# A change to a kernel

A Trainium2 kernel in raw Bass. Each change is traced through the code before it is run; then its result is given, and at the end why.

## The inputs

The reference program's inputs, by name, type and shape:

~~~text
x: float32 [8, 512, 256]
ctx_1024: float32 [8, 512, 256]
L0_attn_ln1_w: float32 [256]
L0_attn_ln1_b: float32 [256]
L0_attn_Wq: float32 [256, 256]
L0_attn_Wk: float32 [256, 256]
L0_attn_Wv: float32 [256, 256]
L0_attn_Wg: float32 [256, 256]
L0_attn_Wgk1: float32 [256, 16]
L0_attn_Wgk2: float32 [16, 256]
L0_attn_bgk2: float32 [256]
L0_attn_rms_w: float32 [64]
L0_attn_Wo: float32 [256, 256]
L0_attn_ln2_w: float32 [256]
L0_attn_ln2_b: float32 [256]
L0_attn_W1: float32 [256, 768]
L0_attn_b1: float32 [768]
L0_attn_W2: float32 [768, 256]
L0_attn_b2: float32 [256]
L0_xattn_wq_w: float32 [256, 256]
L0_xattn_wq_b: float32 [256]
L0_xattn_wk_w: float32 [256, 256]
L0_xattn_wk_b: float32 [256]
L0_xattn_wv_w: float32 [256, 256]
L0_xattn_wv_b: float32 [256]
L0_xattn_wo_w: float32 [256, 256]
L0_xattn_wo_b: float32 [256]
L0_ffn_gate_w: float32 [9, 256]
L0_ffn_dyn_gate_w: float32 [8, 128, 256]
L0_ffn_dyn_up_w: float32 [8, 128, 256]
L0_ffn_dyn_down_w: float32 [8, 256, 128]
L0_ffn_sh_gate_w: float32 [1, 512, 256]
L0_ffn_sh_up_w: float32 [1, 512, 256]
L0_ffn_sh_down_w: float32 [1, 256, 512]
L1_attn_norm_w: float32 [256]
L1_attn_in_proj_w: float32 [1288, 256]
L1_attn_conv_w: float32 [512, 4]
L1_attn_conv_b: float32 [512]
L1_attn_A_log: float32 [8]
L1_attn_D: float32 [8]
L1_attn_dt_bias: float32 [8]
L1_attn_out_proj_w: float32 [256, 512]
L1_xattn_T_field: float32 [32, 32, 16, 16]
L1_xattn_Wq_w: float32 [256, 256]
L1_xattn_Wq_b: float32 [256]
L1_xattn_Wo_w: float32 [256, 256]
L1_xattn_Wo_b: float32 [256]
L1_xattn_proj_w: float32 [24, 64]
L1_xattn_proj_b: float32 [24]
L1_xattn_geo_w: float32 [4]
L1_xattn_temperature: float32 []
L1_ffn_w_gate: int32 [768, 256]
L1_ffn_w_up: int32 [768, 256]
L1_ffn_w_down: int32 [256, 768]
~~~

## The kernel

This version passes the check below. Parts that the changes do not touch are left out, as marked.

~~~python
from contextlib import ExitStack
import concourse.bass as bass
from concourse import mybir
F32 = mybir.dt.float32
F32R = mybir.dt.float32r
I32 = mybir.dt.int32
U32 = mybir.dt.uint32
ALU = mybir.AluOpType
ACT = mybir.ActivationFunctionType
AX = mybir.AxisListType.X
PI = 3.141592653589793
TURN_HI = 6.28125
TURN_LO = 2 * PI - TURN_HI
ROUND = 12582912.0
P = 128
B, T, D = 8, 512, 256
NT = T // P
DC = D // P
GH = 4
XH = 16
XQ = XH // 4
NE, TOPK, CAP, TOP_P, JITTER = 8, 4, 640, 0.75, 0.1
SHF = 4
MH, MN = 8, 128
# ... lines 25 to 34 left out
def flat(v):
    return v.rearrange("p a n -> p (a n)")
# ... lines 37 to 62 left out
class Stage:
# ... lines 64 to 67 left out
        self.turn = dict.fromkeys(self.rings, 0)
        self.ring_sems, self.alone = self, "(none)"
    def go_on(self, before):
        self.rings, self.turn, self.ring_sems = before.rings, before.turn, before
    def sb(self, name, shape, dt=F32):
        return self.ctx.enter_context(self.nc.sbuf_tensor(f"{self.label}_{name}", [P] + shape, dt))
    def sem(self, name):
        if name not in self.sems:
            self.sems[name] = self.pool.take(f"{self.label}_{name}", name.startswith(self.alone))
        return self.sems[name]
    def claim(self, name, ring="short"):
        n, i = divmod(self.turn[ring], len(self.rings[ring]))
        self.turn[ring] += 1
        self.place[name] = (ring, i, n)
        if n:
            self.nc.tensor.wait_ge(self.emptying(name), n)
        return self.region(name)
    def region(self, name):
        ring, i, _ = self.place[name]
        return self.rings[ring][i]
    def filling(self, name):
        return self.ring_sems.sem("psum_full_{}{}".format(*self.place[name]))
    def emptying(self, name):
        return self.ring_sems.sem("psum_free_{}{}".format(*self.place[name]))
    def full(self, name):
        return self.filling(name), self.place[name][2] + 1
    def emptied(self, name):
        return self.emptying(name), self.place[name][2] + 1
# ... lines 96 to 103 left out
def feature_major(st, name, w, col, rhs, tiles=2, m=P, kc=DC):
    o = st.claim(name)
    for i in range(tiles):
        for c in range(kc):
            last = st.nc.tensor.matmul(o[0:m, i, :], w[:, c, col + i * P:col + i * P + m], rhs[:, c, :],
                                       start=c == 0, stop=c == kc - 1)
    last.then_inc(st.filling(name), 1)
def token_major(st, name, lhs, w, kc=DC, base=0):
    o = flat(st.claim(name)[:])
    for t in range(NT):
        for c in range(kc):
            last = st.nc.tensor.matmul(o[:, t * D:t * D + D], lhs[:, base + c, t * P:t * P + P], w[:, base + c, :],
                                       start=c == 0, stop=c == kc - 1)
    last.then_inc(st.filling(name), 1)
class Norm:
    def __init__(self, st, s):
        self.st, self.s = st, s
        self.stats = st.sb(f"stats{s}", [NT, 6])
        self.mv = st.sb(f"mv{s}", [NT, 2])
        self.rstd = st.sb(f"rstd{s}", [NT])
        self.var = st.sb(f"var{s}", [NT])
        self.asked = self.given = 0
    def vector(self, dve, nth, src, dst, ready, rms=False):
        self.moments(dve, nth, src, rms)
        self.apply(dve, src, dst, rms).then_inc(self.st.sem(ready), 1)
    def moments(self, dve, nth, src, rms=False):
        nc, st, s = self.st.nc, self.st, self.s
        self.asked += 1
        for t in range(NT):
            last = nc.vector.bn_stats(self.stats[:, t, :], src[:, t, :])
        last.then_inc(st.sem("dve_step"), 1)
        dve.wait_ge(st.sem("dve_step"), nth())
        for t in range(NT):
            last = nc.vector.bn_aggr(self.mv[:, t, :], self.stats[:, t, :])
        last.then_inc(st.sem("dve_step"), 1)
        dve.wait_ge(st.sem("dve_step"), nth())
        var = self.mv[:, :, 1]
        if rms:
            nc.vector.tensor_tensor(self.var[:], self.mv[:, :, 0], self.mv[:, :, 0], ALU.mult).then_inc(
                st.sem("dve_step"), 1)
            dve.wait_ge(st.sem("dve_step"), nth())
            nc.vector.tensor_tensor(self.var[:], self.var[:], var, ALU.add).then_inc(st.sem(f"var{s}"), 1)
        else:
            nc.vector.tensor_copy(self.var[:], var).then_inc(st.sem(f"var{s}"), 1)
    def apply(self, dve, src, dst, rms=False):
        nc, st, s = self.st.nc, self.st, self.s
# ... lines 150 to 158 left out
        nc, st, s = self.st.nc, self.st, self.s
# ... lines 160 to 168 left out
def features(a, b):
# ... lines 170 to 173 left out
def copy_xT(st, act, name, xT, w=None, bias=None):
# ... lines 175 to 183 left out
def gla_layer(nc, A, K, psum, x_in, x_out, weights, SLOTS):
    weights, = weights
    with ExitStack() as ctx:
        st = Stage(nc, ctx, "gla", psum, K["sems"])
        ident, tri = K["ident"], K["tri"]
        wq, wk, wv, wg, wo, wgk1, wgk2, w1, w2 = (weights[n] for n in
# ... lines 190 to 195 left out
            Z["xT"] = st.sb(f"xT{s}", [DC, T])
# ... lines 197 to 266 left out
        with nc.Block() as block:
# ... lines 268 to 281 left out
                        feature_major(st, f"low{b}", wgk1, 0, Z["xT"], tiles=1, m=LOW)
# ... lines 283 to 371 left out
                        sp.wait_ge(st.sem("x_out"), b + 1)
# ... lines 373 to 440 left out
            def _(dve):
# ... lines 442 to 445 left out
                def step(ins):
                    ins.then_inc(st.sem("dve_step"), 1)
                    dve.wait_ge(st.sem("dve_step"), nth())
                for region in psum:
                    V.memset(region[:], 0.0).then_inc(st.sem("cleared"), 1)
                for what, b, i in work:
# ... lines 452 to 513 left out
                    elif what == "dh":
                        dve.wait_ge(*st.full(f"dh{b}_{i}"))
                        o, Hs, eT = st.region(f"dh{b}_{i}"), Z["Hs"], Z["eT"]
                        for c in range(DC):
                            for r in (0, 64):
                                src, dst = o[r:r + 64, 0, c * P + r:c * P + r + 64], Hs[r:r + 64, i, c, r:r + 64]
# ... lines 520 to 573 left out
                        norms["last"].apply(dve, Z["res"], Z["res"]).then_inc(st.sem("x_out"), 1)
            @block.gpsimd
            def _(pool):
                G = nc.gpsimd
# ... lines 578 to 608 left out
def xattn_layer(nc, A, K, psum, x_in, x_out, weights, SLOTS):
    weights, = weights
    with ExitStack() as ctx:
        st = Stage(nc, ctx, "xattn", psum, K["sems"], {"short": psum[0:REGIONS], "pv": [psum[REGIONS][:, 0, :]],
                                                       "rows": [psum[REGIONS][:, 1, :]]})
        ident = K["ident"]
        wq, wk, wv, wo = (weights[n] for n in ("xwq", "xwk", "xwv", "xwo"))
        XS, RING, STEPS, LEAD = 3, 5, 2 * NT, 16
        EL, QUADS = STEPS * XQ, B * XQ
        LAST = B * EL
        xs = [st.sb(f"x{i}", [NT, D]) for i in range(XS)]
        ctxTs = [st.sb(f"ctxT{i}", [DC, T]) for i in range(2)]
        xT = st.sb("xT", [DC, T])
# ... lines 622 to 627 left out
        recip = st.sb("recip", [NT, 4])
        q_bias, out_bias, v_bias = st.sb("q_bias", [DC]), st.sb("out_bias", [D]), o_T[:, :, 0:P]
        row = st.sb("row", [T], F32R)
        norm = Norm(st, 0)
        def ring(n):
# ... lines 633 to 646 left out
        with nc.Block() as block:
# ... lines 648 to 748 left out
                    sp.dma_start(ctxTs[b % 2][:], features(A["ctxT"], b)).then_inc(st.sem(f"ctx_in{b % 2}"), 16)
# ... lines 750 to 790 left out
                        sp.wait_ge(st.sem("x_out"), b + 1)
# ... lines 792 to 798 left out
            def _(act):
# ... lines 800 to 810 left out
                def high(name, dst, bias, b):
# ... lines 812 to 818 left out
                    last.then_inc(st.sem("high"), 1)
# ... lines 820 to 888 left out
                    dve.wait_ge(st.sem("high"), count)
# ... lines 890 to 930 left out
                        norm.apply(dve, xs[b % XS], xs[b % XS]).then_inc(st.sem("x_out"), 1)
# ... lines 932 to 944 left out
def moe_layer(nc, A, K, psum, x_in, x_out, weights, SLOTS):
    with ExitStack() as both, ExitStack() as ctx:
        weights, next_weights = weights
        banks = [psum[REGIONS][:, i, :] for i in range(2)]
        st = Stage(nc, ctx, "moe", psum, K["sems"], {"short": psum[0:REGIONS], "bank": banks})
        st.alone = ("added", "finished", "gathered")
# ... lines 951 to 954 left out
        sums = nc.dram_tensor("moe_sums", (B * T + CAP, D), F32, kind="Internal").ap()
        xs, xT = both.enter_context(nc.sbuf_tensor("rows_kept", [P, B, NT, D], F32)), st.sb("xT", [B, DC, T])
# ... lines 957 to 979 left out
        after = mamba_program(nc, both, A, K, psum, xs, x_out, next_weights, st)
# ... lines 981 to 1037 left out
        with nc.Block() as block:
# ... lines 1039 to 1154 left out
            def _(sp):
# ... lines 1156 to 1159 left out
                for n in range((B * T + CAP) // T + 1):
                    part = sums[n * T:min(n * T + T, B * T + CAP), :].rearrange("(t p) d -> p t d", p=P)
# ... lines 1162 to 1205 left out
                        last.then_inc(st.sem("x_out"), 1)
# ... lines 1207 to 1222 left out
            def _(dve):
# ... lines 1224 to 1226 left out
                def step(ins):
                    ins.then_inc(st.sem("dve_step"), 1)
                    dve.wait_ge(st.sem("dve_step"), nth())
                def tile(i):
                    return r[:, i, :, 0:NE]
                def spread(i, n=NE):
# ... lines 1233 to 1346 left out
                for what, b, i in work:
# ... lines 1348 to 1411 left out
                    elif what == "apply":
                        norm = norms[b % 2]
                        dve.wait_ge(st.sem(f"rstd{b % 2}"), b // 2 + 1)
                        if b >= 2:
                            dve.wait_ge(st.sem("x_out"), b - 1)
# ... lines 1417 to 1419 left out
            def _(pool):
                G = nc.gpsimd
# ... lines 1422 to 1465 left out
                            pool.wait_ge(st.sem("x_out"), b - 1)
                        norms[b % 2].gpsimd(pool, nth, K["neg_half"], 1e-5)
        st.zero_sems()
def mamba_program(nc, ctx, A, K, psum, xs, x_out, weights, before):
    st = Stage(nc, ctx, "mamba", psum, K["sems"])
# ... lines 1471 to 1475 left out
    normed, xT = st.sb("normed", [NT, D]), st.sb("xT", [DC, T])
# ... lines 1477 to 1484 left out
    sums = nc.dram_tensor("mamba_cs", (B, MH * T), F32, kind="Internal").ap()
# ... lines 1486 to 1537 left out
    mm, tr = nc.tensor.matmul, nc.tensor.transpose
# ... lines 1539 to 1636 left out
            sp.wait_ge(st.sem("x_out"), b + 1)
# ... lines 1638 to 1641 left out
    A_, act_nth = nc.scalar.activation, counter()
# ... lines 1643 to 1712 left out
            last.then_inc(st.sem("x_out"), 1)
    V = nc.vector
    TT, TS, STT = V.tensor_tensor, V.tensor_scalar, V.scalar_tensor_tensor
    dve_nth = counter()
    def vector(dve, what, b, i):
        def step(ins):
            ins.then_inc(st.sem("dve_step"), 1)
            dve.wait_ge(st.sem("dve_step"), dve_nth())
# ... lines 1721 to 1725 left out
            dve.wait_ge(before.sem("x_out"), b + 1)
# ... lines 1727 to 1791 left out
        elif what == "add":
# ... lines 1793 to 1800 left out
            else:
                if b:
                    dve.wait_ge(*st.full(f"y{b - 1}_1"))
                ins = V.tensor_copy(states[:, 0, :], o[:])
            ins.then_inc(st.emptying(f"add{b}_{i}"), 1)
        elif what == "masked":
# ... lines 1807 to 1809 left out
            TT(intra[:, two, :], intra[:, two, :], times(flat(Z["cbm"]), 2), ALU.mult).then_inc(
# ... lines 1811 to 1828 left out
        elif what == "out":
            dve.wait_ge(*st.full(f"out{b}"))
            STT(flat(x), flat(x), 2.0, flat(st.region(f"out{b}")[:]), ALU.mult, ALU.add).then_inc(
# ... lines 1832 to 1837 left out
        elif what == "last":
            dve.wait_ge(st.sem("rstdlast"), b + 1)
            if b:
                dve.wait_ge(st.sem("x_out"), b)
            STT(shift[:], last_norm.mv[:, :, 0], -1.0, last_norm.rstd[:], ALU.mult, ALU.mult).then_inc(
                st.sem("shifts"), 1)
    pool_nth = counter()
    def gpsimd(pool, what, b, i):
# ... lines 1846 to 1849 left out
        elif what == "last" and i == 0:
            if b:
                pool.wait_ge(st.sem("x_out"), b)
            last_norm.gpsimd(pool, pool_nth, K["neg_half"], 1e-5)
    after = Program(work, tensor, sync, scalar, vector, gpsimd)
    after.stored = (st.sem("stored"), 16 * B)
    return after
def psi_layer(nc, A, K, psum, x_in, x_out, weights, SLOTS):
    weights, = weights
    with ExitStack() as ctx:
        st = Stage(nc, ctx, "psi", psum, K["sems"], {"short": psum[0:REGIONS], "pv": [psum[REGIONS][:, i, :]
                                                                                      for i in range(2)]})
        ident = K["ident"]
        wq, wo = weights["pWq"], weights["pWo"]
        G2, GQ, XS, FW = 2 * NT * GH, NT * GH, 4, 81
        xs = [st.sb(f"x{i}", [NT, D]) for i in range(XS)]
        ctxv = st.sb("ctxv", [NT, D])
        ctxT, featT = st.sb("ctxT", [DC, T]), st.sb("featT", [DC, T])
        scale, recipT = st.sb("scale", [DC, T]), st.sb("recipT", [P])
        proj, proj_b = st.sb("proj", [DC, 24 * GH]), st.sb("proj_b", [24 * GH])
        gen = st.sb("gen", [G2, 24])
# ... lines 1871 to 1873 left out
        QT = prods[:, 0, :, :, :].rearrange("p g d n -> p (g d n)").rearrange("p (c n) -> p c n", c=DC)
# ... lines 1875 to 1877 left out
        feat = st.sb("feat", [G2, FW])
        tQ, tK, tL = st.sb("tQ", [GQ, 2, 64], F32R), st.sb("tK", [GQ, 2, 64], F32R), st.sb("tL", [GQ, 64], F32R)
        tS = st.sb("tS", [G2, 64], F32R)
        fA, fL = st.sb("fA", [GH, 2, T], F32R), st.sb("fL", [GH, T], F32R)
        fQ, fK = st.sb("fQ", [2, T], F32R), st.sb("fK", [GH, T], F32R)
        wedge, pTs = st.sb("wedge", [2, T]), [st.sb(f"pT{i}", [NT, T]) for i in range(2)]
        scores = K["rooms"][0][:, 1024:1024 + GQ * T].rearrange("p (i n) -> p i n", i=GQ)
        low, sums, recip = st.sb("low", [2, GQ]), st.sb("sums", [2, GQ]), st.sb("recip", [GQ])
        geo, sign, unsign, neg_g2 = st.sb("geo", [4]), st.sb("sign", [1]), st.sb("unsign", [1]), st.sb("neg_g2", [1])
        g_sq, g_eps = st.sb("g_sq", [1]), st.sb("g_eps", [1])
        half = K["rooms"][0][:, 1024 + GQ * T:1024 + GQ * T + G2]
        norm = Norm(st, 0)
        TURNS = (("wide", 0), ("rest", 0), ("narrow", 0), ("wide", 1), ("wide", 2), ("rest", 1), ("wide", 3))
        NEEDS = {0: (0, 1, 2), 1: (3,), 2: (4, 5), 3: (6,)}
# ... lines 1892 to 1958 stand in the diff
            @block.tensor
            def _(pe):
                mm, tr = nc.tensor.matmul, nc.tensor.transpose
                for what, b, i in work:
                    if what == "xT":
# ... lines 1964 to 1985 stand in the diff
                        o = st.claim(f"fT{b}_{i}")
                        kind, n = TURNS[i]
                        for a in range(2):
                            for t in range(NT):
                                g = t * GH + (n if kind == "wide" else 2 * n)
                                if kind == "wide":
                                    src = (tK if a else tQ)[:, g, :, :]
                                elif kind == "rest":
                                    src = tS[:, g:g + 2, :] if a else tL[:, g:g + 2, :]
                                else:
                                    src = tS[:, GQ + g + 2 * a:GQ + g + 2 * a + 2, :]
                                last = tr(o[:, a, t * P:t * P + P], flat(src).bitcast(F32), ident[:])
                        last.then_inc(st.filling(f"fT{b}_{i}"), 1)
                    elif what == "score" and i < GQ:
                        h, t = divmod(i, NT)
                        if t == 0:
                            for k in NEEDS[h]:
                                pe.wait_ge(*st.emptied(f"fT{b}_{k}"))
# ... lines 2004 to 2006 left out
                        mm(o[:, 0, :], q, fL[:, h, :], start=False, stop=True)
                        mm(o[:, 1, :], fQ[:, h // 2, t * P:t * P + P], fK[:, h, :], start=True, stop=True).then_inc(
                            st.filling(f"s{b}_{i}"), 1)
                    elif what == "turn":
                        h, k = divmod(i, 2)
                        pe.wait_ge(st.sem("exped"), GH * b + h + 1)
                        o = st.claim(f"pT{b}_{h}_{k}")
                        for a in range(2):
                            j = 2 * k + a
                            for t in range(NT):
                                last = tr(o[:, a, t * P:t * P + P],
# ... lines 2018 to 2035 stand in the diff
                    elif what == "spread":
                        pe.wait_ge(*st.emptied(f"sums{b}"))
                        o = st.claim(f"spread{b}")
                        for c in range(DC):
                            for t in range(NT):
                                for r in range(2):
                                    k = NT * (2 * c + r) + t
                                    last = mm(o[64 * r:64 * r + 64, c, t * P:t * P + P],
                                              ident[0:GQ, k:k + 1].to_broadcast([GQ, 64]), recipT[0:GQ, :],
# ... lines 2045 to 2053 stand in the diff
                    if b >= XS:
                        sp.wait_ge(st.sem("stored"), 16 * (b - XS + 1))
                    sp.dma_start(xs[b % XS][:], tokens(x_in, b)).then_inc(st.sem(f"x_in{b % XS}"), 16)
                def load_ctxT(b):
                    if b:
                        sp.wait_ge(*st.full(f"gen{b - 1}"))
                    sp.dma_start(ctxT[:], features(A["ctxT"], b)).then_inc(st.sem("ctxT_in"), 16)
                def load_ctxv(b):
                    if b:
                        sp.wait_ge(*st.full(f"pv{b - 1}_{DC - 1}"))
# ... lines 2064 to 2067 left out
                with nc.allow_non_contiguous_dma("small arrays, once"):
                    for h in range(GH):
                        sp.dma_start(proj[64 * (h % 2):64 * (h % 2) + 64, h // 2, 24 * h:24 * h + 24],
                                     A["proj_w"]).then_inc(st.sem("proj_in"), 16)
                        sp.dma_start(proj_b[:, 24 * h:24 * h + 24],
                                     A["proj_b"].rearrange("(a n) -> a n", a=1).broadcast_to([P, 24])).then_inc(
                                         st.sem("proj_in"), 16)
# ... lines 2075 to 2080 left out
                for what, b, i in work:
                    if what == "angles" and i == 3 and b + 1 < B:
                        load_ctxT(b + 1)
                    elif what == "score" and i == 11 and b:
                        load_ctxv(b)
                    elif what == "norm":
                        sp.wait_ge(st.sem("x_out"), b + 1)
                        sp.dma_start(tokens(x_out, b), xs[b % XS][:]).then_inc(st.sem("stored"), 16)
                        if b + XS < B:
                            load_x(b + XS)
                sp.wait_ge(st.sem("stored"), 16 * B)
            @block.scalar
            def _(act):
                A_ = nc.scalar.activation
                for what, b, i in work:
                    if what == "xT":
                        act.wait_ge(*st.full(f"xT{b}"))
                        if b:
                            act.wait_ge(*st.full(f"Q{b - 1}"))
# ... lines 2100 to 2106 stand in the diff
                            act.wait_ge(st.sem("paired"), b)
                        o = st.region(f"Q{b}")
                        for c in range(DC):
                            last = A_(QT[:, c, :], o[:, c, :], ACT.Identity, bias=K["pWq_b"][:, c:c + 1])
                        last.then_inc(st.emptying(f"Q{b}"), 1)
                    elif what == "growth":
                        act.wait_ge(st.sem("theta"), b + 1)
                        A_(growth[:], gen[:, :, 16:24], ACT.Exp).then_inc(st.sem("exp_theta"), 1)
# ... lines 2115 to 2121 stand in the diff
                        o = st.region(f"fT{b}_{i}")
# ... lines 2123 to 2135 stand in the diff
                        if i >= 2:
                            act.wait_ge(*st.emptied(f"s{b}_{i - 2}"))
                        A_(wedge[:, i % 2, :], st.region(f"s{b}_{i}")[:, 0, :], ACT.Relu).then_inc(
                            st.sem("wedge_in"), 1)
                        act.wait_ge(st.sem("wedge_in"), GQ * b + i + 1)
                        A_(wedge[:, i % 2, :], wedge[:, i % 2, :], ACT.Sqrt, scale=g_sq[:], bias=g_eps[:]).then_inc(
                            st.sem("wedge_root"), 1)
                    elif what == "exp":
                        act.wait_ge(*st.emptied(f"s{b}_{NT * i + NT - 1}"))
                        for k in range(NT * i, NT * i + NT):
                            last = A_(scores[:, k, :], scores[:, k, :], ACT.Exp, scale=-1.0,
                                      bias=low[:, b % 2, k:k + 1], accum_out=sums[:, b % 2, k:k + 1])
                        last.then_inc(st.sem("exped"), 1)
                    elif what == "turn" and i >= 4:
                        h, k = divmod(i, 2)
                        act.wait_ge(*st.full(f"pT{b}_{h}_{k}"))
                        act.wait_ge(*st.full(f"pv{b}_0"))
                        A_(pTs[h % 2][:, 2 * k:2 * k + 2, :], st.region(f"pT{b}_{h}_{k}")[:], ACT.Copy).then_inc(
                            st.emptying(f"pT{b}_{h}_{k}"), 1)
                    elif what == "sums":
                        act.wait_ge(*st.full(f"sums{b}"))
                        if b:
                            act.wait_ge(*st.full(f"spread{b - 1}"))
                        A_(recipT[0:GQ, :], st.region(f"sums{b}")[0:GQ, 0, 0:P], ACT.Copy).then_inc(
                            st.emptying(f"sums{b}"), 1)
                    elif what == "spread":
                        act.wait_ge(*st.full(f"spread{b}"))
                        if b:
                            for c in range(DC):
                                act.wait_ge(*st.emptied(f"pv{b - 1}_{c}"))
                        A_(scale[:], st.region(f"spread{b}")[:], ACT.Copy).then_inc(st.emptying(f"spread{b}"), 1)
            @block.vector
            def _(dve):
# ... lines 2169 to 2171 left out
                qg, kg = slice(0, GQ), slice(GQ, G2)
                re, im = z[:, 0, :, 0:8], z[:, 1, :, 0:8]
                theta = gen[:, :, 16:24]
                turn = [turns[:, a, :].rearrange("p (g n) -> p g n", g=G2) for a in range(2)]
# ... lines 2176 to 2178 left out
                def step(ins):
                    ins.then_inc(st.sem("dve_step"), 1)
                    dve.wait_ge(st.sem("dve_step"), nth())
# ... lines 2182 to 2195 left out
                def features_of(b, i):
# ... lines 2197 to 2219 left out
                    elif i == 4:
                        TT(feat[:, :, 36:64], flat_pairs(0), flat_pairs(1), ALU.subtract).then_inc(st.sem("paired"), 1)
                    elif i == 5:
                        V.tensor_copy(feat[:, qg, 64:72], re[:, qg, :])
                        V.tensor_copy(feat[:, qg, 72:80], im[:, qg, :])
                        TS(tmp[:, qg, :], re[:, kg, :], geo[:, 1:2], None, ALU.mult)
                        step(TS(tmp[:, kg, :], im[:, kg, :], geo[:, 1:2], None, ALU.mult))
                    elif i == 6:
                        STT(feat[:, kg, 64:72], im[:, kg, :], geo[:, 2:3], tmp[:, qg, :], ALU.mult, ALU.add)
                        STT(feat[:, kg, 72:80], re[:, kg, :], neg_g2[:], tmp[:, kg, :], ALU.mult, ALU.add)
                        dve.wait_ge(st.sem("norms"), b + 1)
                        V.tensor_copy(feat[:, qg, 80:81], n2[:, 1, qg].unsqueeze(2))
                        step(TS(feat[:, kg, 80:81], n2[:, 1, kg].unsqueeze(2), geo[:, 3:4], None, ALU.mult))
                def split_of(b, i):
                    if i == 0:
                        dve.wait_ge(st.sem("paired"), b + 1)
# ... lines 2236 to 2242 stand in the diff
                        narrow, high = feat[:, :, 64:FW], tS[:, :, 0:17]
                        step(V.tensor_copy(high, narrow))
                        V.tensor_copy(tS[:, qg, 17:34], high[:, qg, :].bitcast(F32))
                        V.tensor_copy(tS[:, kg, 34:51], high[:, kg, :].bitcast(F32))
                        TT(tS[:, qg, 34:51], narrow[:, qg, :], high[:, qg, :].bitcast(F32), ALU.subtract)
                        TT(tS[:, kg, 17:34], narrow[:, kg, :], high[:, kg, :].bitcast(F32), ALU.subtract).then_inc(
                            st.sem("featured"), 1)
                def angles_of(b, i):
                    if i == 0:
                        dve.wait_ge(*st.full(f"gen{b}"))
                        if b == 0:
                            dve.wait_ge(st.sem("proj_in"), 32 * GH)
                        o = st.region(f"gen{b}")
                        for a in range(2):
                            last = TT(gen[:, a * GQ:a * GQ + GQ, :].rearrange("p (t h) n -> p t (h n)", t=NT),
                                      f3(o[:, a, 0:96 * NT], NT), times(proj_b[:], NT), ALU.add)
                        last.then_inc(st.emptying(f"gen{b}"), 1)
                    elif i == 1:
                        dve.wait_ge(*st.emptied(f"gen{b}"))
# ... lines 2262 to 2274 left out
                V.memset(proj[:], 0.0).then_inc(st.sem("zeroed"), 1)
# ... lines 2276 to 2287 left out
                V.memset(fK[:].bitcast(F32), 0.0).then_inc(st.sem("fT_zeros"), 1)
                for what, b, i in work:
                    if what == "score":
                        if i:
                            j = i - 1
                            dve.wait_ge(st.sem("wedge_root"), GQ * b + j + 1)
                            if j % NT == 0 and b:
                                dve.wait_ge(*st.full(f"pT{b - 1}_{j // NT}_1"))
# ... lines 2296 to 2298 left out
                    elif what == "features":
                        features_of(b, i)
                    elif what == "split":
                        split_of(b, i)
                    elif what == "angles":
                        angles_of(b, i)
                    elif what == "turn" and i < 4:
                        h, k = divmod(i, 2)
                        dve.wait_ge(*st.full(f"pT{b}_{h}_{k}"))
                        if b:
# ... lines 2309 to 2315 stand in the diff
                        V.reciprocal(recip[:], sums[:, b % 2, :]).then_inc(st.sem("recip"), 1)
                    elif what == "scaled":
                        dve.wait_ge(*st.full(f"pv{b}_{i}"))
                        dve.wait_ge(*st.emptied(f"spread{b}"))
                        dve.wait_ge(*st.full(f"Q{min(b + 3, B - 1)}"))
                        TT(featT[:, i, :], st.region(f"pv{b}_{i}"), scale[:, i, :], ALU.mult).then_inc(
                            st.emptying(f"pv{b}_{i}"), 1)
                    elif what == "residual":
                        x = xs[b % XS]
                        dve.wait_ge(*st.full(f"out{b}"))
                        dve.wait_ge(st.sem("biased"), b + 1)
                        TT(flat(x[:]), flat(x[:]), flat(st.region(f"out{b}")[:]), ALU.add).then_inc(
                            st.emptying(f"out{b}"), 1)
# ... lines 2329 to 2335 stand in the diff
                nth = counter()
                def step(ins):
                    ins.then_inc(st.sem("pool_step"), 1)
                    pool.wait_ge(st.sem("pool_step"), nth())
                for what, b, i in work:
                    if what == "xT":
                        x = xs[b % XS]
                        pool.wait_ge(*st.full(f"xT{b}"))
                        G.tensor_tensor(x[:], x[:], times(K["pWo_b"], NT), ALU.add).then_inc(st.sem("biased"), 1)
                    elif what == "features" and i == 1:
                        pool.wait_ge(st.sem("n2"), b + 1)
                        step(G.tensor_scalar(n2[:, 1, :], n2[:, 0, :], 1e-6, None, ALU.add))
# ... lines 2348 to 2353 stand in the diff
    with ExitStack() as ctx:
        st = Stage(nc, ctx, "ffn", psum, K["sems"])
        ident = K["ident"]
        x, h = st.sb("x", [B, NT, D]), st.sb("h", [2, HF, T])
        xhi, xlo = (st.sb(n, [2, DC, T], F32R) for n in ("xhi", "xlo"))
        silu, shift = st.sb("silu", [2, T]), st.sb("shift", [2, NT])
        norms = [Norm(st, s) for s in range(2)]
        whi, wlo = ({n: st.sb(f"{n}_{part}", [DC, HID], F32R) for n in ("w_gate", "w_up")} for part in ("hi", "lo"))
        w_down = st.sb("w_down", list(weights["w_down"].shape[1:]))
# ... lines 2363 to 2379 left out
        with nc.Block() as block:
# ... lines 2381 to 2411 left out
            def _(sp):
                for b in range(B):
                    sp.dma_start(x[:, b, :, :], tokens(x_in, b)).then_inc(st.sem(f"x_in{b}"), 16)
                for b in range(B):
                    sp.wait_ge(st.sem("x_out"), b + 1)
                    sp.dma_start(tokens(x_out, b), x[:, b, :, :]).then_inc(st.sem("stored"), 16)
                sp.wait_ge(st.sem("stored"), 16 * B)
            @block.scalar
            def _(act):
# ... lines 2421 to 2423 left out
                A_(w_down[:], weights["w_down"].bitcast(I32), ACT.Copy).then_inc(st.sem("act_step"), 1)
                act.wait_ge(st.sem("act_step"), nth())
                A_(w_down[:], w_down[:], ACT.Copy, scale=1.0 / 127.0).then_inc(st.sem("w_down"), 1)
                for what, b, e in work:
                    if what == "xT":
# ... lines 2429 to 2431 left out
                        A_(xhi[:, b % 2, :, :], st.region(f"xT{b}")[:], ACT.Copy).then_inc(st.sem("xhi"), 1)
                    elif what == "hidden":
                        n = HF * b + e
                        act.wait_ge(*st.full(f"gu{b}_{e}"))
                        if n >= 2:
                            act.wait_ge(*st.emptied("gu{}_{}".format(*divmod(n - 2, HF))))
                        A_(silu[:, n % 2, :], st.region(f"gu{b}_{e}")[:, 0, :], ACT.Silu).then_inc(st.sem("silu"), 1)
                    elif what == "apply":
# ... lines 2440 to 2443 left out
                        last.then_inc(st.sem("x_out"), 1)
            @block.vector
            def _(dve):
                V = nc.vector
                nth = counter()
                def low(b):
                    dve.wait_ge(st.sem("xhi"), b + 1)
                    V.tensor_tensor(xlo[:, b % 2, :, :], st.region(f"xT{b}")[:], xhi[:, b % 2, :, :].bitcast(F32),
                                    ALU.subtract).then_inc(st.emptying(f"xT{b}"), 1)
                weights.arrive(dve)
                for n in ("w_gate", "w_up"):
                    V.tensor_scalar(whi[n][:], weights[n].bitcast(I32), 1.0 / 127.0, None, ALU.mult).then_inc(
                        st.sem(f"split_{n}"), 1)
                    dve.wait_ge(st.sem(f"split_{n}"), 1)
                    V.scalar_tensor_tensor(wlo[n][:], weights[n].bitcast(I32), 1.0 / 127.0, whi[n][:].bitcast(F32),
                                           ALU.mult, ALU.subtract).then_inc(st.sem(f"split_{n}"), 1)
                    if n == "w_gate":
                        low(0)
                for what, b, e in work:
# ... lines 2463 to 2481 left out
                    elif what == "apply":
                        norm = norms[b % 2]
                        dve.wait_ge(st.sem(f"rstd{b % 2}"), b // 2 + 1)
                        if b >= 2:
                            dve.wait_ge(st.sem("x_out"), b - 1)
# ... lines 2487 to 2494 left out
                            pool.wait_ge(st.sem("x_out"), b - 1)
                        norms[b % 2].gpsimd(pool, nth, K["neg_half"], 1e-5)
        st.zero_sems()
class Weights:
# ... lines 2499 to 2509 left out
    def load(self, sp, A):
        for name, dst in self.arrays.items():
            src = A[name]
            if src.shape[0] < P:
                dst = dst[0:src.shape[0], 0, :]
            else:
                src = tiles_of(src)
# ... lines 2517 to 2519 left out
    def arrive(self, eng, name=None):
        for sem in dict.fromkeys(self.sem_of.values()):
            eng.wait_ge(sem, 16 * sum(s is sem for s in self.sem_of.values()))
            if name is not None and sem is self.sem_of[name]:
                break
FIRST = 6
# ... lines 2526 to 2533 left out
def build(nc, A, out, run=6):
    with ExitStack() as ctx:
        def sb(name, shape, dt=F32):
            return ctx.enter_context(nc.sbuf_tensor(name, [P] + shape, dt))
        psum = [ctx.enter_context(nc.psum_tensor(f"region{r}", [P, 2, 512], F32)) for r in range(REGIONS + 1)]
        rooms = [sb("weights_even", [9300]), sb("weights_odd", [4608])]
        arrived = [[ctx.enter_context(nc.semaphore(f"weights_in{i}"))] for i in range(len(LAYERS))]
        arrived[0].insert(0, ctx.enter_context(nc.semaphore("first_weights_in")))
# ... lines 2542 to 2545 left out
        weights = [Weights(nc, rooms[i % 2], arrived[i], names, shapes, FIRST if i == 0 else 0)
# ... lines 2547 to 2559 left out
        spread = ("b2", "xwo_b", "pWo_b", "dt_bias", "A_log", "geo_w", "temperature")
# ... lines 2561 to 2597 left out
def kernel(**inputs):
# ... lines 2599 to 2627 left out
    A = {n[3:]: nc.dram_tensor(n, v.shape, mybir.dt.from_np(v.dtype), kind="ExternalInput").ap()
# ... lines 2629 to 2632 left out
~~~

## The check

Each version is built for the chip and then run in the instruction-level simulator with its race detector on. The run must end, and the outputs must be finite and agree with the reference within bounds. A version can fail by a data race, a semaphore race, a deadlock, NaN or inf, wrong values, a read of memory that it has not written, or a refusal by the build. The simulator fills memory that was never written with NaN and refuses most reads of bytes that still belong to an earlier tile.

## Change 1, to the kernel above

~~~diff
--- before.py
+++ after.py
@@ -1892,67 +1892,74 @@
         def order():
             for b in range(-2, B + 1):
                 yield "score", b, 0
+                yield "recip", b - 1, 0
                 yield "features", b + 1, 0
+                yield "score", b, 1
+                yield "sums", b - 1, 0
                 yield "features", b + 1, 1
-                yield "pv", b - 1, 0
-                yield "score", b, 1
                 yield "score", b, 2
-                yield "sums", b - 1, 0
-                yield "fT", b, 4
+                yield "turn", b - 1, 4
                 yield "score", b, 3
+                yield "spread", b - 1, 0
                 yield "features", b + 1, 2
+                yield "turn", b - 1, 5
                 yield "score", b, 4
-                yield "turn", b - 1, 4
-                yield "spread", b - 1, 0
-                yield "turn", b - 1, 5
                 yield "xT", b + 2, 0
                 yield "turn", b - 1, 6
-                yield "turn", b - 1, 7
-                yield "fT", b, 5
                 yield "score", b, 5
                 yield "features", b + 1, 3
+                yield "turn", b - 1, 7
                 yield "score", b, 6
+                yield "fT", b, 4
+                yield "score", b, 7
+                yield "features", b + 1, 4
+                yield "fT", b, 5
+                yield "Q", b + 2, 0
+                yield "score", b, 8
+                yield "Q", b + 2, 1
+                yield "pv", b - 1, 2
+                yield "score", b, 9
+                yield "features", b + 1, 5
+                yield "pv", b - 1, 3
+                yield "score", b, 10
                 yield "fT", b, 6
-                yield "score", b, 7
-                yield "score", b, 8
-                yield "features", b + 1, 4
-                yield "Q", b + 2, 0
-                yield "score", b, 9
+                yield "gen", b + 2, 0
+                yield "features", b + 1, 6
                 yield "scaled", b - 1, 0
+                yield "score", b, 11
+                yield "gen", b + 2, 1
                 yield "split", b + 1, 0
-                yield "features", b + 1, 5
-                yield "score", b, 10
-                yield "pv", b - 1, 1
-                yield "features", b + 1, 6
-                yield "score", b, 11
-                yield "split", b + 1, 1
-                yield "gen", b + 2, 0
                 yield "score", b, 12
                 yield "scaled", b - 1, 1
                 yield "angles", b + 2, 0
                 yield "score", b, 13
+                yield "out", b - 1, 0
+                yield "split", b + 1, 1
                 yield "angles", b + 2, 1
                 yield "score", b, 14
+                yield "out", b - 1, 1
                 yield "angles", b + 2, 2
+                yield "split", b + 1, 2
                 yield "score", b, 15
                 yield "angles", b + 2, 3
                 yield "exp", b, 0
                 yield "growth", b + 2, 0
-                yield "out", b - 1, 0
+                yield "score", b, 16
                 yield "fT", b + 1, 0
                 yield "exp", b, 1
-                yield "score", b, 16
                 yield "residual", b - 1, 0
+                yield "fT", b + 1, 1
+                yield "turn", b, 0
                 yield "norm", b - 1, 0
-                yield "turn", b, 0
+                yield "turn", b, 1
                 yield "exp", b, 2
-                yield "turn", b, 1
                 yield "turn", b, 2
-                yield "fT", b + 1, 1
                 yield "fT", b + 1, 2
+                yield "turn", b, 3
                 yield "exp", b, 3
-                yield "turn", b, 3
+                yield "pv", b, 0
                 yield "sin", b + 2, 0
+                yield "pv", b, 1
                 yield "fT", b + 1, 3
         work = [(what, b, i) for what, b, i in order() if 0 <= b < B]
         with nc.Block() as block:
@@ -1964,22 +1971,32 @@
                         pe.wait_ge(st.sem(f"x_in{b % XS}"), 16 * (b // XS + 1))
                         transposes(st, pe, f"xT{b}", xs[b % XS], ident[:])
                     elif what == "Q":
-                        pe.wait_ge(*st.emptied(f"xT{b}"))
-                        if b == 0:
-                            weights.arrive(pe)
-                        feature_major(st, f"Q{b}", wq, 0, featT)
+                        if i == 0:
+                            pe.wait_ge(*st.emptied(f"xT{b}"))
+                            if b == 0:
+                                weights.arrive(pe)
+                            st.claim(f"Q{b}")
+                        o = st.region(f"Q{b}")
+                        for c in range(DC):
+                            last = mm(o[:, i, :], wq[:, c, i * P:i * P + P], featT[:, c, :],
+                                      start=c == 0, stop=c == DC - 1)
+                        if i == DC - 1:
+                            last.then_inc(st.filling(f"Q{b}"), 1)
                     elif what == "gen":
-                        pe.wait_ge(*st.emptied(f"Q{b}"))
-                        pe.wait_ge(st.sem("ctxT_in"), 16 * (b + 1))
-                        if b == 0:
-                            pe.wait_ge(st.sem("proj_in"), 32 * GH)
-                        o = st.claim(f"gen{b}")
-                        for a, src in enumerate((QT, ctxT)):
-                            for t in range(NT):
-                                for c in range(DC):
-                                    last = mm(o[:, a, 96 * t:96 * t + 96], src[:, c, t * P:t * P + P], proj[:, c, :],
-                                              start=c == 0, stop=c == DC - 1)
-                        last.then_inc(st.filling(f"gen{b}"), 1)
+                        if i == 0:
+                            pe.wait_ge(st.sem("ctxT_in"), 16 * (b + 1))
+                            if b == 0:
+                                pe.wait_ge(st.sem("proj_in"), 32 * GH)
+                            st.claim(f"gen{b}")
+                        else:
+                            pe.wait_ge(*st.emptied(f"Q{b}"))
+                        o, a, src = st.region(f"gen{b}"), 1 - i, QT if i else ctxT
+                        for t in range(NT):
+                            for c in range(DC):
+                                last = mm(o[:, a, 96 * t:96 * t + 96], src[:, c, t * P:t * P + P], proj[:, c, :],
+                                          start=c == 0, stop=c == DC - 1)
+                        if i:
+                            last.then_inc(st.filling(f"gen{b}"), 1)
                     elif what == "fT":
                         if i == 0:
                             pe.wait_ge(st.sem("featured"), b + 1)
@@ -2018,18 +2035,19 @@
                                           scores[:, h * NT + t, j * P:j * P + P], ident[:])
                         last.then_inc(st.filling(f"pT{b}_{h}_{k}"), 1)
                     elif what == "pv":
+                        c, part = divmod(i, 2)
                         if i == 0:
                             pe.wait_ge(st.sem("ctxv_in"), 16 * (b + 1))
-                        for h in (2 * i, 2 * i + 1):
-                            pe.wait_ge(*st.emptied(f"pT{b}_{h}_0"))
-                            pe.wait_ge(*st.emptied(f"pT{b}_{h}_1"))
-                        o = st.claim(f"pv{b}_{i}", ring="pv")
-                        for j in range(NT):
+                        for h in (2 * c, 2 * c + 1):
+                            pe.wait_ge(*st.emptied(f"pT{b}_{h}_{part}"))
+                        o = st.region(f"pv{b}_{c}") if part else st.claim(f"pv{b}_{c}", ring="pv")
+                        for j in (2 * part, 2 * part + 1):
                             for r in range(2):
-                                h = 2 * i + r
+                                h = 2 * c + r
                                 last = mm(o[64 * r:64 * r + 64, :], ctxv[:, j, 64 * h:64 * h + 64],
                                           pTs[r][:, j, :], start=j == 0, stop=j == NT - 1)
-                        last.then_inc(st.filling(f"pv{b}_{i}"), 1)
+                        if part:
+                            last.then_inc(st.filling(f"pv{b}_{c}"), 1)
                     elif what == "sums":
                         pe.wait_ge(st.sem("recip"), b + 1)
                         tr(st.claim(f"sums{b}")[0:GQ, 0, 0:P], recip[:], ident[:]).then_inc(st.filling(f"sums{b}"), 1)
@@ -2045,9 +2063,17 @@
                                               start=True, stop=True)
                         last.then_inc(st.filling(f"spread{b}"), 1)
                     elif what == "out":
-                        for c in range(DC):
-                            pe.wait_ge(*st.emptied(f"pv{b}_{c}"))
-                        token_major(st, f"out{b}", featT, wo)
+                        if i == 0:
+                            for c in range(DC):
+                                pe.wait_ge(*st.emptied(f"pv{b}_{c}"))
+                            st.claim(f"out{b}")
+                        o = flat(st.region(f"out{b}")[:])
+                        for t in (2 * i, 2 * i + 1):
+                            for c in range(DC):
+                                last = mm(o[:, t * D:t * D + D], featT[:, c, t * P:t * P + P], wo[:, c, :],
+                                          start=c == 0, stop=c == DC - 1)
+                        if i:
+                            last.then_inc(st.filling(f"out{b}"), 1)
             @block.sync
             def _(sp):
                 def load_x(b):
@@ -2100,7 +2126,7 @@
                         if b >= 4:
                             act.wait_ge(*st.full(f"out{b - 4}"))
                         A_(featT[:], st.region(f"xT{b}")[:], ACT.Copy).then_inc(st.emptying(f"xT{b}"), 1)
-                    elif what == "Q":
+                    elif what == "Q" and i == DC - 1:
                         act.wait_ge(*st.full(f"Q{b}"))
                         if b:
                             act.wait_ge(*st.full(f"gen{b - 1}"))
@@ -2115,7 +2141,7 @@
                     elif what == "sin":
                         act.wait_ge(st.sem("angle"), b + 1)
                         A_(angle[:], angle[:], ACT.Sin).then_inc(st.sem("sines"), 1)
-                    elif what == "fT":
+                    elif what == "fT" and i not in (1, 2):
                         act.wait_ge(*st.full(f"fT{b}_{i}"))
                         if i == 0:
                             act.wait_ge(*(st.full(f"s{b - 1}_{GQ - 1}") if b else (st.sem("fT_zeros"), 1)))
@@ -2123,13 +2149,10 @@
                         kind, n = TURNS[i]
                         if kind == "wide":
                             last = A_(fA[:, n, :, :], o[:], ACT.Copy)
-                        elif kind == "rest":
+                        else:
                             A_(fL[0:64, 2 * n, :], o[0:64, 0, :], ACT.Copy)
                             A_(fL[64:P, 2 * n + 1, :], o[64:P, 0, :], ACT.Copy)
                             last = A_(fQ[:, n, :], o[:, 1, :], ACT.Copy)
-                        else:
-                            A_(fK[0:64, 0::2, :], o[0:64, :, :], ACT.Copy)
-                            last = A_(fK[64:P, 1::2, :], o[64:P, :, :], ACT.Copy)
                         last.then_inc(st.emptying(f"fT{b}_{i}"), 1)
                     elif what == "score" and i < GQ:
                         act.wait_ge(*st.full(f"s{b}_{i}"))
@@ -2236,7 +2259,10 @@
                         if b:
                             dve.wait_ge(*st.full(f"fT{b - 1}_{len(TURNS) - 1}"))
                         V.tensor_copy(q_high, q_wide)
-                        step(V.tensor_copy(tK[:], feat[:, kg, 0:64].unsqueeze(2).to_broadcast([P, GQ, 2, 64])))
+                        V.tensor_copy(tK[:], feat[:, kg, 0:64].unsqueeze(2).to_broadcast([P, GQ, 2, 64])).then_inc(
+                            st.sem("high"), 1)
+                    elif i == 1:
+                        dve.wait_ge(st.sem("high"), b + 1)
                         TT(q_low, q_wide, q_high.bitcast(F32), ALU.subtract)
                         TT(tL[:], feat[:, kg, 0:64], tK[:, :, 0, :].bitcast(F32), ALU.subtract)
                     else:
@@ -2309,7 +2335,20 @@
                             dve.wait_ge(*st.full(f"pv{b - 1}_1"))
                         V.tensor_copy(pTs[h % 2][:, 2 * k:2 * k + 2, :], st.region(f"pT{b}_{h}_{k}")[:]).then_inc(
                             st.emptying(f"pT{b}_{h}_{k}"), 1)
-                    elif what == "sums":
+                    elif what == "fT" and i in (1, 2):
+                        dve.wait_ge(*st.full(f"fT{b}_{i}"))
+                        if b == 0:
+                            dve.wait_ge(st.sem("fT_zeros"), 1)
+                        o = st.region(f"fT{b}_{i}")
+                        if i == 1:
+                            V.tensor_copy(fL[0:64, 0, :], o[0:64, 0, :])
+                            V.tensor_copy(fL[64:P, 1, :], o[64:P, 0, :])
+                            last = V.tensor_copy(fQ[:, 0, :], o[:, 1, :])
+                        else:
+                            V.tensor_copy(fK[0:64, 0::2, :], o[0:64, :, :])
+                            last = V.tensor_copy(fK[64:P, 1::2, :], o[64:P, :, :])
+                        last.then_inc(st.emptying(f"fT{b}_{i}"), 1)
+                    elif what == "recip":
                         dve.wait_ge(st.sem("exped"), GH * (b + 1))
                         if b:
                             dve.wait_ge(*st.full(f"sums{b - 1}"))
@@ -2329,7 +2368,9 @@
                     elif what == "norm":
                         x = xs[b % XS]
                         dve.wait_ge(*st.emptied(f"out{b}"))
-                        norm.vector(dve, nth, x, x, "x_out")
+                        if b:
+                            dve.wait_ge(st.sem("x_out"), b)
+                        norm.moments(dve, nth, x)
             @block.gpsimd
             def _(pool):
                 G = nc.gpsimd
@@ -2348,6 +2389,12 @@
                         G.tensor_tensor(n2[:, 1, :], n2[:, 1, :], half, ALU.pow).then_inc(st.sem("norms"), 1)
                     elif what == "norm":
                         norm.gpsimd(pool, nth, K["neg_half"], 1e-5)
+                        x = xs[b % XS]
+                        pool.wait_ge(st.sem("rstd0"), b + 1)
+                        for t in range(NT):
+                            last = G.tensor_scalar(x[:, t, :], x[:, t, :], norm.mv[:, t, 0:1], norm.rstd[:, t:t + 1],
+                                                   ALU.subtract, ALU.mult)
+                        last.then_inc(st.sem("x_out"), 1)
         st.zero_sems()
 def ffn_layer(nc, A, K, psum, x_in, x_out, weights, SLOTS):
     weights, = weights
~~~

### Trace

1. Hunks in the diff's order:
- `order()`: a new sequence. `recip` is split off `sums`; `Q`, `gen` and `out` have two parts, `pv` four, `split` three.
- PE `Q`, `gen`: claim at part 0, `filling` at part 1. `gen` part 0 is the `ctxT` half, part 1 the `QT` half.
- PE `pv`: `c, part = divmod(i, 2)`, in the "pv" ring.
- PE `out`: two tokens-tiles per part.
- ACT: `Q` only at `i == DC - 1`; `fT` except 1 and 2.
- DVE: `split_of` with semaphore "high"; `fT` 1 and 2 into `fL`, `fQ`, `fK`; `recip`; `norm` keeps only `moments`.
- GpSimd: applies the norm to `x` and increments "x_out".

2. Part indices. `Q` i=0 and 1 writes `o[:, i, :]`, one bank each. `gen`: `a = 1 - i`, so i=0 writes bank 1 from `ctxT` and i=1 bank 0 from `QT`, as `angles_of` reads them (`a*GQ`). `out` i=0 writes columns 0 to 511 and i=1 columns 512 to 1023, one bank each. Every column group opens with `start=c == 0` and closes before the next opens. Closed.

3. `pv`: is an accumulation broken by the split? `pv` 0 covers c=0, j=0,1; `pv` 1 covers j=2,3 with `start=j == 0` false. The two heads write partitions 0–63 and 64–127, which are separate quadrants, and the Trainium skill makes zero regions per bank and quadrant. Intervening matmuls (`score 9` between parts 2 and 3) use the short ring, other banks. The sum carries over. Waits: part 0 needs `pT_h_0`, which supplies j=0,1; part 1 needs `pT_h_1`, j=2,3. All four turns of a pair precede their use. Closed.

4. `pTs` reuse. ACT turn 4 to 7 wait `full(pv{b}_0)`, now incremented at part 1, after all reads for heads 0 and 1. DVE turns 0 to 3 wait `full(pv{b-1}_1)`, incremented at `pv` 3. `load_ctxv` waits the same count at `score 11`, after `pv` 3 in PE order. Closed by `if part: last.then_inc`.

5. `featT` holds both xT and the scaled product. At trip k=1, `scaled 0` waits `full(Q3)`, incremented at Q part 1, after both parts read it. At k=2, `xT4` waits `full(out0)`, incremented at out part 1. At k=7 `scaled 6` waits Q7, not a later one; the reads of `out5` are covered because DVE already ran `residual 5`, which waited `full(out5)`. Closed.

6. `gen` part 0 no longer waits for `emptied(Q)`. It reads only `ctxT`, guarded by `ctxT_in`, and part 1 takes the wait before reading `QT`. `load_ctxT` waits `full(gen{b-1})`, given after both halves. ACT's `Q{b}` waits `full(gen{b-1})` and `paired` before writing `QT` over `prods`; the next features writes come after `angles`, which wait `full(gen)`. Closed.

7. `fT` 1 and 2 on DVE: may they overwrite `fL`, `fQ`, `fK` while batch b-1's scores read them? The explicit wait on `s{b-1}_15` stayed on ACT. DVE has, at position `score 16` ahead of these, waited `wedge_root` for j=15, which ACT raises after `full(s_15)`; `full(fT{b}_1)` is also a later PE increment, and the skill has matmuls complete in program order. Both cover it. For b=0 it waits `fT_zeros`. Readers: `NEEDS[0] = (0, 1, 2)` waits all three emptyings before score 0, and later heads follow on PE. With `narrow` only at i=2 and `rest` at 1 and 5, ACT's `else` serves only i=5. Both new copies have one PSUM input and SBUF outputs of matching shape ([64, 512] or [64, 2, 512]); DVE already writes F32R tiles. Closed.

8. `split`. i=0 raises "high" on the `tK` copy and i=1 waits b+1; one increment per batch, and the earlier `q_high` copy precedes it on the FIFO engine. The step removed took its `nth()` along. `full(fT{b-1}_6)` at i=0 protects `tQ`, `tK`, `tL`, `tS` for all three parts; `fT` 6 is ordered before `split 0` on PE. "featured" still comes only from the last part. `angles` now runs between parts; its scratch and `q_wide` are defined in omitted lines, while the visible reads of split are `feat` and its own outputs.

9. Norm. `var0` is raised after the `bn_aggr` wait, so GpSimd sees `mv`. `pool.wait_ge(st.sem("rstd0"), b + 1)` orders `rstd`; the waits in other layers imply one increment per call, though `gpsimd`'s body is omitted. Can batch b's `moments` overwrite `mv` while GpSimd applies b-1? `dve.wait_ge(st.sem("x_out"), b)` comes first: at b=1 it needs the apply of 0. The four applies touch disjoint `x[:, t, :]` and only the last increments; the skill says each Q7 core runs its share in order and completion joins all eight, so it covers the first three. SP's store waits b+1. `x` comes to GpSimd after the residual through `emptied(out)` and `var0`. The operands are all SBUF, with [P, 1] scalars. Closed.

10. Short-ring deadlock. The regions are two banks each and PSUM has eight, so at most three short regions; the value of REGIONS is omitted, three is taken. A claim waits for the third claim before it. Middle trip, PE claims: s0, s1, sums, s2, turn4, s3, spread, turn5, s4, xT, turn6, s5, turn7, s6, fT4, s7, fT5, Q, s8, s9, s10, fT6, gen, s11, s12, s13, out, s14, s15, fT0, fT1, turn0, turn1, turn2, fT2, turn3, fT3.
- Score i is emptied by DVE at position i+1. s4 waits s3: DVE runs only `features 2` between. out waits s11: DVE passes `split 0`, needing fT6, filled before s11.
- s10 waits Q: filled by part 1 before s9; ACT empties it after score 8, its `paired` count coming from features 4.
- s13 waits gen: filled before s12; DVE reaches `angles 0` after `scaled 1`, whose `pv` 3 precedes s10.
- fT0 waits out: DVE's `residual` follows `score 16`, which needs s15 only, already issued.
- turn2 waits fT1: DVE empties it before its own turn 0. turn1 waits fT0: ACT, before exp 1. fT2 waits turn0, turn3 waits turn1, fT3 waits turn2, all served by DVE in this order.
- s0 next waits fT2, s1 waits turn3, sums waits fT3.
No cycle.

11. Edge trips. k=-1 claims xT1, Q1, gen1, fT0 to fT3; fT2 waits gen1, emptied by angles before. k=7 has no Q or gen: s10 waits fT5, turn0 waits out, both emptied earlier. k=8 has only the batch 7 tail, in order. No cycle.

12. `recip` early: DVE waits `exped` GH*(b+1), from exp 3 of the trip before, which needs only `score 16`; it also waits `full(sums{b-1})` before rewriting `recip`. PE `sums` waits "recip". Closed. The semaphore pool gains only "high" among the visible names; its limit is omitted.

13. No printed line fails. The riskiest access is GpSimd reading `mv` and `rstd` across batches, closed by the `x_out` wait before `moments`; next is DVE writing `fL` and `fK`, closed by `wedge_root`. What remains open is the omitted scratch and the semaphore pool. The forecast is a pass.

Verdict before the run: it passes the check (chance of passing: 84 in 100).

### Result

The version passed the check. It also gave the right result on a Trainium2 chip.

## Why change 1 passed

A near version failed with a data race:

~~~text
RaceCondition: Single-core race (core 0)
WRITE(psi_mv0) without proper synchronization with prior op READ(psi_mv0) which is Pool instruction #301, but this WRITE is only synchronized with Pool instructions through #298.
Prior Instruction I-20566 :  PL TensorScalarPtr wait:S[gla_pool_step]>=6 out=[dt.float32@psi_x1_set:[[1024, 128], [1, 256]]] in=[dt.float32@psi_x1_set:[[1024, 128], [1, 256]], dt.float32@psi_mv0_set:[[8, 128], [1, 1]], dt.float32@psi_rstd0_set:[[4, 128], [1, 1]]] op0=AluOpType.subtract reverse0=False op1=AluOpType.mult reverse1=False apply_transpose=False is_tensor_scalar_addr=False is_scalar_tensor_tensor=False is_tensor_tensor_scan=False negate_second_output=False 
[cut]
~~~

From that version to this one:

~~~diff
--- before.py
+++ after.py
@@ -2369,4 +2369,6 @@
                         x = xs[b % XS]
                         dve.wait_ge(*st.emptied(f"out{b}"))
+                        if b:
+                            dve.wait_ge(st.sem("x_out"), b)
                         norm.moments(dve, nth, x)
             @block.gpsimd
~~~

The change moves the last read of `norm.mv` from the Vector engine to GpSimd: the four `G.tensor_scalar(...)` calls take `norm.mv[:, t, 0:1]` and `norm.rstd[:, t:t + 1]`. There is a single `norm = Norm(st, 0)`, so the next batch's `bn_aggr` in `moments` overwrites the same `mv`. Before the change the apply ran on the Vector queue, through `norm.vector`, with the moments.

The rule comes from the code: a Vector write of `mv` must wait for a semaphore that GpSimd raises after its reads. The line is `dve.wait_ge(st.sem("x_out"), b)` before `norm.moments(dve, nth, x)`; `x_out` rises once per batch, on the last of the four applies. By the Trainium skill each Q7 core takes its share of the next instruction only after its share of the one before, and an instruction completes only when all eight cores have. All four use the same partitions, so that increment covers the first three.

The near version lacks only that wait. Its message names an unordered WRITE of `psi_mv0` after Pool #301, a `TensorScalarPtr` reading `psi_mv0` and `psi_rstd0` into `psi_x1`. The write is likely the next batch's `bn_aggr`; the message does not print it.

The trace in hindsight. The forecast was right, and step 9 decided it, asking the very question the near version answers and closing it with the `x_out` wait. Step 7 has one false statement: "Both new copies have one PSUM input and SBUF outputs of matching shape ([64, 512] or [64, 2, 512])". There are five copies, three for `fT` 1 and two for `fT` 2, and `fQ[:, 0, :]` from `o[:, 1, :]` is [128, 512]; the shapes still match. Step 9 leaned on the left-out body of `Norm.gpsimd`, step 10 on an unprinted `REGIONS`, steps 8 and 12 on left-out scratch lines and the semaphore limit. The pass settles these doubts for the runs made.

To carry over. When the last reader of a single reused statistics buffer moves to another engine, check that the next batch's writer is ordered after that reader's last instruction, as here by a wait for a semaphore that it raises.
